# A change to a kernel

A Trainium2 kernel in raw Bass. Each change is traced through the code before it is run; then its result is given, and at the end why.

## The inputs

From the reference program:

~~~python
kernel_name = 'mk_seq_postln_d1_jaxref_r8_1719be'
_drawn_inputs = setup_inputs
def setup_inputs(seed: int=0):
    np.random.seed(seed)
    _w = jnp.asarray
    def _L0_attn_setup():
        import jax, jax.numpy as jnp
        import numpy as np
        import math
        N_HEADS = 16
        WINDOW_SIZE = 128
        DILATION = 4
        def _sparse_mask(S, window, dilation):
            i = jnp.arange(S)[:, None]
            j = jnp.arange(S)[None, :]
            win = (j <= i) & (j >= i - window + 1)
            base = i - window - dilation
            dil = (j <= base) & (jnp.mod(base - j, dilation) == 0)
            return win | dil
        key = jax.random.key(seed)
        k1, k2, k3 = jax.random.split(key, 3)
        B, S, D = (2, 256, 128)
        x = jax.random.normal(k1, (B, S, D), dtype=jnp.float32)
        qkv = 0.01 * jax.random.normal(k2, (3 * D, D), dtype=jnp.float32)
        wo = 0.01 * jax.random.normal(k3, (D, D), dtype=jnp.float32)
        return {'x': x, 'qkv': qkv, 'wo': wo}
    _L0_attn_in = _L0_attn_setup()
    def _L0_ffn_setup():
        import jax, jax.numpy as jnp
        import numpy as np
        NUM_EXPERTS = 8
        TOP_K = 2
        D = 128
        H = 4 * D
        B, S = (4, 256)
        key = jax.random.key(seed)
        ks = jax.random.split(key, 8)
        s = 0.02
        return {'x': jax.random.normal(ks[0], (B, S, D), dtype=jnp.float32), 'gate_w': jax.random.normal(ks[1], (NUM_EXPERTS, D), dtype=jnp.float32) * s, 'gate_b': jnp.zeros((NUM_EXPERTS,), dtype=jnp.float32), 'w1': jax.random.normal(ks[2], (NUM_EXPERTS, D, H), dtype=jnp.float32) * s, 'b1': jnp.zeros((NUM_EXPERTS, H), dtype=jnp.float32), 'w2': jax.random.normal(ks[3], (NUM_EXPERTS, H, D), dtype=jnp.float32) * s, 'b2': jnp.zeros((NUM_EXPERTS, D), dtype=jnp.float32)}
    _L0_ffn_in = _L0_ffn_setup()
    _d = {'L0_attn_x': _L0_attn_in['x'], 'L0_attn_qkv': _L0_attn_in['qkv'], 'L0_attn_wo': _L0_attn_in['wo'], 'L0_ffn_gate_w': _L0_ffn_in['gate_w'], 'L0_ffn_gate_b': _L0_ffn_in['gate_b'], 'L0_ffn_w1': _L0_ffn_in['w1'], 'L0_ffn_b1': _L0_ffn_in['b1'], 'L0_ffn_w2': _L0_ffn_in['w2'], 'L0_ffn_b2': _L0_ffn_in['b2']}
    _x0 = _d['L0_attn_x']
    _d['L0_attn_x'] = jax.random.normal(jax.random.fold_in(jax.random.key(seed), 1), (8, 512, 128), dtype=_x0.dtype)
    del _x0
    return _d
def setup_inputs(seed=0):
    import zlib
    import numpy as np
    out = dict(_drawn_inputs(seed))
    spreads = {'L0_ffn_gate_b': (0.0, 0.1), 'L0_ffn_b1': (0.0, 0.485), 'L0_ffn_b2': (0.0, 0.1)}
    factors = {'L0_attn_qkv': 8.0, 'L0_attn_wo': 8.0}
    for name, (base, spread) in spreads.items():
        noise = np.random.default_rng([zlib.crc32(name.encode()), seed]).standard_normal(out[name].shape)
        drawn = base * np.exp(spread * noise) if base else spread * noise
        out[name] = jnp.asarray(drawn.astype(out[name].dtype))
    for name, factor in factors.items():
        out[name] = (out[name] * factor).astype(out[name].dtype)
    return out
~~~

## The kernel

This version passes the check below. Parts that the changes do not touch are left out, as marked.

~~~python
from contextlib import ExitStack
import concourse.bass as bass
from concourse import mybir
FP32 = mybir.dt.float32
FP32R = mybir.dt.float32r
BF16 = mybir.dt.bfloat16
ALU = mybir.AluOpType
ACT = mybir.ActivationFunctionType
AX = mybir.AxisListType
B, S, D = 8, 512, 128
H, DH = 16, 8
P = 128
NB = S // P
TB = B * NB
WINDOW, DILATION = 128, 4
E, FH = 8, 512
NCH = FH // P
CH = E * NCH
# ... lines 19 to 21 left out
BELOW = -3e38
G = 4
UNITS = 4
SLOTS = G * UNITS
# ... lines 26 to 28 left out
VW = DH + 1
# ... lines 30 to 34 left out
NC3 = 3
PREP = [(0, "xT"), (2, "q"), (3, "k"), (10, "V")]
POST = [(4, "OA"), (6, "OB"), (7, "AT"), (8, "proj"), (12, "yT"), (14, "gate")]
MAXES = [(1, "m1"), (5, "m2"), (9, "m3"), (13, "m0")]
# ... lines 39 to 45 stand in the diff
def is_at(b, n):
    return isinstance(b, int) and b == n
def body_steps(b):
    return BODY_FIRST if is_at(b, 0) else BODY_LAST if is_at(b, B - 1) else BODY_MID
def in_body(b, name):
    k = [n for _, n in body_steps(b)].index(name) + 1
    if is_at(b, 0):
        return len(START) + k
    if is_at(b, B - 1):
# ... lines 55 to 60 stand in the diff
        return in_body(b, name)
    if is_at(b, B - 1):
        return BASE_TAIL + [n for _, n in POST].index(name) + 1
    return in_body(b + 1, name)
# ... lines 65 to 70 stand in the diff
        return 3 * B if is_at(f, B - 1) else 2 + 2 + 3 * f + 1
    k = 1 if name == "wT" else 2
    if is_at(f, 0):
        return k
    if is_at(f, 1):
        return 2 + k
    return 2 + 2 + 3 * (f - 2) + 1 + k
def build(nc, x, qkv, wo, gate_w, gate_b, w1, b1, w2, b2, maskq, maskk, stack_rows, ident, select, out):
    ctx = ExitStack()
    with ctx:
        def sb(name, shape, dt=FP32):
            return ctx.enter_context(nc.sbuf_tensor(name, shape, dt))
        def pb(name):
            return ctx.enter_context(nc.psum_tensor(name, [P, S], FP32))
        def sem(name):
            return ctx.enter_context(nc.semaphore(name))
        QS = sb("QS", [P, 2, H, S], FP32R)
        KS = sb("KS", [P, 2, UNITS, S], FP32R)
        split = sb("split", [P, 4, S], FP32R)
        PR = sb("PR", [P, 2, G, PW])
        VA = sb("VA", [P, 2, NB, H, 2 * VW])
        yT_all = sb("yT_all", [P, B, S])
        logits = sb("logits", [P, TB, E])
        w_all = sb("w_all", [P, TB, 2, E], FP32R)
        W1 = sb("W1", [P, E, FH])
        x_in = sb("x_in", [P, NB, D])
        y = sb("y", [P, NB, D])
        xT = sb("xT", [P, S])
# ... lines 99 to 101 left out
        mask_q = sb("mask_q", [P, S], BF16)
        mask_k = sb("mask_k", [P, S], BF16)
        idf = sb("idf", [P, P])
# ... lines 105 to 111 stand in the diff
        b1T = sb("b1T", [P, CH])
        b2s = sb("b2s", [2 * E, D])
        gbias = sb("gbias", [P, E])
        rank = sb("rank", [P, E])
        mx = sb("mx", [P, 2, NB, G])
        rec = sb("rec", [P, 2, NB, G, 2])
        stats = sb("stats", [P, NB, 6])
        mean_var = sb("mean_var", [P, NB, 2])
        var_eps = sb("var_eps", [P, NB])
# ... lines 121 to 126 stand in the diff
        ST = [pb(f"ST{i}") for i in range(3)]
        SM = [pb(f"SM{i}") for i in range(2)]
        OP = [pb(f"OP{i}") for i in range(2)]
        SIDE = pb("SIDE")
        HB = ST + [OP[1]]
        OE = SM
# ... lines 133 to 138 stand in the diff
        side_filled, side_drained = sem("side_filled"), sem("side_drained")
        hi_ready, scratch_in, stack_in, mrow_in = sem("hi_ready"), sem("scratch_in"), sem("stack_in"), sem("mrow_in")
        smax_filled, smax_read = sem("smax_filled"), sem("smax_read")
        st_filled, exp_done, masked, pv_done, o_copied = sem("st_filled"), sem("exp_done"), sem("masked"), sem("pv_done"), sem("o_copied")
        norm_step, ln_step, y_ready = sem("norm_step"), sem("ln_step"), sem("y_ready")
        gate_step, gexp_ready, gdiff_ready, kept = sem("gate_step"), sem("gexp_ready"), sem("gdiff_ready"), sem("kept")
        w1_split, w2_split, y_split = sem("w1_split"), sem("w2_split"), sem("y_split")
        h_filled, gelu_done, hhi_done, hlo_done = sem("h_filled"), sem("gelu_done"), sem("hhi_done"), sem("hlo_done")
        w2_done, wb_filled, wb_copied = sem("w2_done"), sem("wb_filled"), sem("wb_copied")
        scaled, added, ff_filled, ff_drained = sem("scaled"), sem("added"), sem("ff_filled"), sem("ff_drained")
        wtok_ready, ff_step, out_in = sem("wtok_ready"), sem("ff_step"), sem("out_in")
        sel_in, sel_ready = sem("sel_in"), sem("sel_ready")
        past_wait = sem("past_wait")
        var_ready, rstd_ready = sem("var_ready"), sem("rstd_ready")
        prf = PR[:, :, :, :].rearrange("p a g c -> p (a g c)")
        hf = [prf[:, S * i:S * (i + 1)] for i in range(4)]
        wb_sb = [prf[:, S * (4 + i):S * (5 + i)] for i in range(2)]
# ... lines 156 to 162 stand in the diff
        STACK_IN = 16 * 2 * G
        SCRATCH_IN = 16 * 6
# ... lines 165 to 174 left out
        def unit_of(b, p, s):
            return (b, p, s) if s < UNITS else (b + 1, 1 - p, s - UNITS)
# ... lines 177 to 188 stand in the diff
            sp.dma_start(b2s[E:2 * E, :], b2[:, :]).then_inc(mask_in, 16)
            sp.dma_start(gbias[:], gate_b.rearrange("(o e) -> o e", o=1).broadcast_to([P, E])).then_inc(mask_in, 16)
            sp.dma_start(select_in, select[:, :]).then_inc(sel_in, 16)
            sp.dma_start(y[:], x_v[0]).then_inc(xres_loaded, 16)
            def m_rows(b, p, s):
                sp.wait_ge(side_drained, side_of(f"m{s}", b))
                for g in range(G):
                    sp.dma_start(QS[32 * g + ROW_M:32 * g + ROW_M + 1, p, G * g + s, :].bitcast(FP32),
                                 m_row[g:g + 1, s % 2, :].bitcast(FP32)).then_inc(mrow_in, 16)
            def stacks(b, p):
                for j, name in enumerate("qk"):
                    sp.wait_ge(side_drained, side_of(name, b))
                    for t, lo in enumerate([(0, 0, 1), (0, 1, 0)][j]):
# ... lines 202 to 207 stand in the diff
                        dst = KS[rows, p, :, :] if j else QS[rows, p, 4 * g:4 * g + 4, :]
                        src = scratch[j].rearrange("(r h) c -> r h c", h=H)[:, 4 * g:4 * g + 4, :]
# ... lines 210 to 216 stand in the diff
            sp.dma_start(x_in[:], x_v[1]).then_inc(x_loaded, 16)
            m_rows(0, 0, 0)
            sp.wait_ge(sel_ready, 1)
            sp.dma_start(W1[:], w1.rearrange("e d f -> d e f")).then_inc(w1_in, 16)
            def body(b, p):
                m_rows(b, p, 1)
                if not is_at(b, B - 1):
                    if not is_at(b, 0):
                        sp.wait_ge(st_filled, b * (SLOTS * NC3))
# ... lines 226 to 228 left out
                    else:
                        sp.wait_ge(stack_in, STACK_IN)
# ... lines 231 to 236 stand in the diff
                if not is_at(b, B - 1):
                    sp.wait_ge(side_filled, side_of("xT", b + 1))
                    own_wait(nc.sync)
# ... lines 240 to 248 stand in the diff
            batches(sp, store)
            sp.wait_ge(out_in, 16 * (B + 1))
            sp.wait_ge(x_loaded, 16 * (B + 1))
            sp.wait_ge(scratch_in, B * SCRATCH_IN + 32)
        @block.gpsimd
        def _(pool):
# ... lines 255 to 261 stand in the diff
            nc.gpsimd.tensor_copy(sel[:].rearrange("j e p -> j (e p)"), select_in).then_inc(sel_ready, 1)
            def mask_own(b, s):
                pool.wait_ge(exp_done, (b * UNITS + s + 1) * (G * NC3))
# ... lines 265 to 272 left out
            def normalise(f):
                power(f)
                pool.wait_ge(rstd_ready, f + 1)
                own_wait(nc.gpsimd)
                for k in range(NB):
                    last = nc.gpsimd.tensor_scalar(y[:, k, :], y[:, k, :], mean_var[:, k, 0:1], rstd[:, k:k + 1],
                                                   ALU.subtract, ALU.mult)
                last.then_inc(y_ready, 1)
            def keep(f):
                pool.wait_ge(side_drained, side_of("yT", f))
                nc.gpsimd.tensor_copy(yT_all[:, bass.ds(f, 1), :].rearrange("p o c -> p (o c)"), T[:, :]).then_inc(kept, 1)
            def body(b, p):
# ... lines 285 to 288 left out
                mask_own(b, 2)
                if not is_at(b, 0):
# ... lines 291 to 298 stand in the diff
                    pool.wait_ge(ff_drained, ff_side_of("b2", f))
                else:
                    pool.wait_ge(added, f * E + e)
                nc.gpsimd.tensor_tensor(acc[p], acc[p], part[e % 2], ALU.add).then_inc(added, 1)
# ... lines 303 to 308 stand in the diff
            power(B - 1 + B)
        @block.scalar
        def _(act):
            def copy_side(dst, src, name, b, scale=None):
                act.wait_ge(side_filled, side_of(name, b))
                if scale is None:
                    return nc.scalar.copy(dst, src)
                return nc.scalar.mul(dst, src, scale)
            def evacuate(name, b, p):
                if name == "xT":
                    copy_side(xT[:], SIDE[:], name, b).then_inc(side_drained, 1)
                elif name in "qk":
                    if not is_at(b, 0):
                        act.wait_ge(scratch_in, b * SCRATCH_IN + 32)
                    copy_side(split[:, 2 * "qk".index(name), :], SIDE[:], name, b).then_inc(hi_ready, 1)
# ... lines 324 to 336 stand in the diff
                    if not (isinstance(u, int) and u < 2):
                        act.wait_ge(mrow_in, (u - 1) * (16 * G))
                    copy_side(m_row[:, s % 2, :], SIDE[0:G, :], name, b, -1.0).then_inc(side_drained, 1)
                elif name == "AT":
                    if not is_at(b, 0):
                        act.wait_ge(kept, b + 1)
# ... lines 343 to 369 stand in the diff
                    s, g = divmod(i, G)
                    u = b * UNITS + s
                    if g == 0 and not (isinstance(u, int) and u < 2):
                        act.wait_ge(pv_done, u - 1)
                    for c in range(NC3):
                        act.wait_ge(st_filled, b * (SLOTS * NC3) + i * NC3 + c + 1)
# ... lines 376 to 378 left out
                        if c == 1:
                            for name in [n for j, n in body_steps(b) if j == i]:
# ... lines 381 to 384 left out
                                else:
                                    evacuate(name, b - 1, 1 - p)
                    if i == 4 and not is_at(b, 0):
# ... lines 388 to 398 stand in the diff
            def hidden_hi(f, m):
                n = f * CH + m
# ... lines 401 to 403 left out
                nc.scalar.copy(KS[:, 0, m % 4, :], hf[m % 4]).then_inc(hhi_done, 1)
            def ff_body(f, p):
                for m in range(CH):
# ... lines 407 to 415 left out
                    if m % NCH == 1:
                        e = m // NCH
                        act.wait_ge(wb_filled, f * E + e + 1)
# ... lines 419 to 427 stand in the diff
        def _(dve):
            for e in range(E):
                nc.vector.memset(rank[:, e:e + 1], float(E - e))
# ... lines 431 to 443 stand in the diff
                def step(ins):
                    k[0] += 1
                    ins.then_inc(sem_, 1)
                    dve.wait_ge(sem_, before + k[0])
                    assert k[0] <= per
                return step
# ... lines 450 to 479 left out
            def post(name, b):
                dve.wait_ge(side_filled, side_of(name, b))
                if name in ("OA", "OB"):
                    half = "OA OB".split().index(name)
                    step = chain(norm_step, b * 2 + half, 1)
                    o = SIDE[:].rearrange("p (k g w) -> p k g w", k=NB, g=G)
                    step(nc.vector.reciprocal(rec[:, half], o[:, :, :, DH:2 * VW:VW]))
                    a = att[:].rearrange("p k (g s d) -> p k g s d", g=G, s=UNITS)
                    for t in range(2):
                        last = nc.vector.tensor_tensor(
                            a[:, :, :, 2 * half + t, :], o[:, :, :, VW * t:VW * t + DH],
                            rec[:, half, :, :, t].unsqueeze(3).broadcast_to([P, NB, G, DH]), ALU.mult)
                    last.then_inc(side_drained, 1)
                elif name == "proj":
                    step = chain(ln_step, b * 2, 2)
                    dve.wait_ge(xres_loaded, (b + 1) * 16)
                    last = nc.vector.tensor_tensor(y[:], SIDE[:].rearrange("p (k d) -> p k d", k=NB), y[:], ALU.add)
                    last.then_inc(side_drained, 1)
                    dve.wait_ge(side_drained, side_of(name, b))
                    bn_stats(y, step)
                    variance(step)
                elif name == "gate":
# ... lines 502 to 539 stand in the diff
                    for c in range(NC3):
                        maxima(0, 0, s, g, c)
            def body(b, p):
                for i in range(SLOTS):
                    s, g = divmod(i, G)
                    for c in range(NC3):
                        if not (is_at(b, B - 1) and s >= 2):
                            maxima(*unit_of(b, p, s + 2), g, c)
                        if c == 1:
                            for name in [n for j, n in body_steps(b) if j == i]:
                                if name in ("q", "k"):
# ... lines 551 to 582 stand in the diff
                if not (is_at(f, 0) and e < 2):
                    dve.wait_ge(added, f * E + e - 1)
                nc.vector.tensor_tensor(part[e % 2], OE[e % 2][:], wb_sb[e % 2], ALU.mult).then_inc(scaled, 1)
            def finish(f, p, steps):
                result = SIDE[:].rearrange("p (k d) -> p k d", k=NB)
                dst = out_sb[p].rearrange("p (k d) -> p k d", k=NB)
                step = chain(ff_step, f * 2 + min(steps), 2)
# ... lines 590 to 601 left out
                if 3 in steps:
                    last.then_inc(ff_drained, 1)
            def ff_body(f, p):
# ... lines 605 to 611 stand in the diff
                    if m % NCH == 3:
                        e = m // NCH - 1
                        if e >= 0:
# ... lines 615 to 620 stand in the diff
                        if m == 18:
                            dve.wait_ge(ff_filled, ff_side_of("wT", f))
                            take_w(f + 1)
                        if m == 26:
# ... lines 625 to 635 stand in the diff
        @block.tensor
        def _(pe):
            mm = nc.tensor.matmul
            def side(name, b):
                pe.wait_ge(side_drained, side_of(name, b) - 1)
            def blocks(k):
                return slice(k * P, (k + 1) * P)
            def side_step(name, b):
                side(name, b)
                if name == "xT":
                    pe.wait_ge(x_loaded, (b + 1) * 16)
                    for k in range(NB):
                        last = nc.tensor.transpose(SIDE[:, blocks(k)], x_in[:, k, :], idf[:])
                elif name in ("q", "k"):
                    last = mm(SIDE[:], WT[:, "qk".index(name), :], xT[:], start=True, stop=True)
# ... lines 651 to 656 stand in the diff
                    for k in range(NB):
                        last = nc.tensor.transpose(SIDE[0:G, blocks(k)], mx[:, s % 2, k, :], idf[:])
                elif name in ("OA", "OB"):
                    half = "OA OB".split().index(name)
                    pe.wait_ge(o_copied, b * 2 + half + 1)
# ... lines 662 to 699 left out
            def outputs(b, p, s, kb):
                pe.wait_ge(masked, (b * UNITS + s) * NB + kb + 1)
                if kb == 0:
                    if s == 0:
                        pe.wait_ge(side_drained, side_of("V", b))
                    if s % 2 == 0 and not is_at(b, 0):
                        pe.wait_ge(o_copied, b * 2 - 1 + s // 2)
                for g in range(G):
                    last = mm(OP[s // 2][32 * g:32 * g + 2 * VW, kb * P:S], VA[:, p, kb, G * g + s, :],
                              PR[:, s % 2, g, OFF[kb]:OFF[kb] + S - kb * P],
                              start=(s % 2 == 0 and kb == 0), stop=(s % 2 == 1 and kb == NB - 1), skip_group_check=True)
                if kb == NB - 1:
                    last.then_inc(pv_done, 1)
            def side_steps_of(b, i):
                for name in [n for j, n in body_steps(b) if j == i]:
                    if name in ("xT", "q", "k", "V", "m0"):
                        side_step(name, b + 1)
                    elif name[0] == "m":
# ... lines 718 to 740 stand in the diff
            def body(b, p):
                for i in range(SLOTS):
                    s, g = divmod(i, G)
                    if g == 0:
                        pe.wait_ge(mrow_in, (b * UNITS + s + 1) * (16 * G))
# ... lines 746 to 753 left out
                    if s:
                        outputs(b, p, s - 1, g)
# ... lines 756 to 767 stand in the diff
                last.then_inc(ff_filled, 1)
            def biases(f, p):
                pe.wait_ge(ff_drained, ff_side_of("b2", f) - 1)
                mm(SIDE[:], b2s[:], wT[:, p, :].bitcast(FP32), start=True, stop=True).then_inc(ff_filled, 1)
            def result(f, p):
                pe.wait_ge(ff_drained, ff_side_of("out", f) - 1)
# ... lines 774 to 777 left out
            def spread(f, p, e):
                if not (is_at(f, 0) and e == 0):
                    pe.wait_ge(wb_copied, f * E + e)
                mm(WB[:], sel[:, e, :], wT[:, p, :], start=True, stop=True).then_inc(wb_filled, 1)
            def first_product(f, p, m):
                e, c = divmod(m, NCH)
# ... lines 784 to 789 stand in the diff
                    pe.wait_ge(gelu_done, n - 3)
                for k, (a, b_) in enumerate(((0, 0), (0, 1), (1, 0))):
# ... lines 792 to 805 left out
            def ff_body(f, p):
                for m in range(CH):
                    if m % NCH == 0:
                        spread(f, p, m // NCH)
                    first_product(f, p, m)
                    if m >= LAG:
# ... lines 812 to 817 stand in the diff
                        if m == 20:
                            weights_T(f + 1, 1 - p)
                        if m == 24:
# ... lines 821 to 827 stand in the diff
            result(B - 1, 1)
def kernel(**inputs):
# ... lines 830 to 850 left out
    data.update(maskq=maskq, maskk=maskk, stack_rows=stack_rows, ident=ident, select=select)
# ... lines 852 to 859 left out
~~~

## The check

Each version is built for the chip and then run in the instruction-level simulator with its race detector on. The run must end, and the outputs must be finite and agree with the reference within bounds. A version can fail by a data race, a semaphore race, a deadlock, NaN or inf, wrong values, a read of memory that it has not written, or a refusal by the build. The simulator fills memory that was never written with NaN and refuses most reads of bytes that still belong to an earlier tile. The race detector takes semaphore waits and drains, with what follows from them, as order. Queue order serves between TensorE's matmuls and transposes, except in the row-tile case below; on another engine it does not order a compute instruction's write after an earlier compute instruction's read, whatever the distance. It also counts as data races, when nothing orders them, two engines on one PSUM bank and 32-partition quadrant, reads included; two matmuls from different row tiles of one tiling mode into one bank and quadrant; and two Pool instructions in which different Q7 cores both read or both write the same 16 partitions, the cores being counted from each operand's start partition. A wait on an engine's compute instruction covers its earlier compute instructions. Most reads of SBUF or PSUM bytes last written under another tensor's name are refused, padding included.

## Change 1, to the kernel above

~~~diff
--- before.py
+++ after.py
@@ -39,7 +39,7 @@
 BODY_FIRST = sorted(PREP + MAXES)
 BODY_MID = sorted(PREP + MAXES + POST)
 BODY_LAST = sorted(MAXES[:3] + POST)
-START = ["w0", "w1", "w2", "w3", "gw", "b1", "xT", "q", "k", "V", "m0"]
+START = ["w", "xT", "q", "k", "V", "gb", "m0"]
 BASE_MID = len(START) + len(BODY_FIRST)
 BASE_LAST = BASE_MID + len(BODY_MID) * (B - 2)
 BASE_TAIL = BASE_LAST + len(BODY_LAST)
@@ -55,6 +55,8 @@
         return BASE_LAST + k
     return BASE_MID + len(BODY_MID) * (b - 1) + k
 def side_of(name, b):
+    if name in ("w", "gb"):
+        return START.index(name) + 1
     if name in ("xT", "q", "k", "V", "m0"):
         return START.index(name) + 1 if is_at(b, 0) else in_body(b - 1, name)
     if name in ("m1", "m2", "m3"):
@@ -65,6 +67,14 @@
 FF_POST = [(10, "out")]
 FF_PREP = [(20, "wT"), (24, "b2")]
 FINISH_AT = [12, 13, 16, 17]
+FF_TAIL = [(2, "OA"), (4, "OB"), (6, "AT"), (8, "proj"), (15, "yT"), (17, "gate")]
+GATE_AT = [21, 23, 25, 29]
+GATE_EXP_AT = 26
+W1_AT = 8
+GATE_SLOTS = [12, 12, 12, 14]
+GATE_EXP_SLOT = 13
+GATES = [(0, (B - 2) * NB), ((B - 2) * NB, B * NB)]
+GATE_STEPS = [5, 3, 4, 8]
 LAG = 3
 def ff_side_of(name, f):
     if name == "out":
@@ -105,7 +115,7 @@
         idb = sb("idb", [P, P], BF16)
         sel = sb("sel", [2 * E, E, P], FP32R)
         wrows = W1[:, 4, :].rearrange("p (i d) -> p i d", i=4)
-        grows = W1[:, 6, 0:P]
+        gate_rows, b1_rows = W1[0:E, 6, 0:P], W1[0:CH, 7, 0:P]
         select_in = W1[0:2 * E, 0:2, :].rearrange("j a c -> j (a c)")
         WT = sb("WT", [P, 4, D])
         gwT = sb("gwT", [P, E])
@@ -121,6 +131,7 @@
         rstd = sb("rstd", [P, NB])
         minus_half = sb("minus_half", [P, NB])
         gs = sb("gs", [P, 8, TB])
+        gt = sb("gt", [P, 5, TB, E])
         w_tok = sb("w_tok", [P, NB, 2, E])
         wT = sb("wT", [2 * E, 2, S], FP32R)
         m_row = wT[0:G, :, :]
@@ -133,6 +144,7 @@
         WB = OP[0]
         scratch = nc.dram_tensor("scratch", [2, ROWS * H, S], FP32, kind="Internal").ap()
         const_in, mask_in, w1_in = sem("const_in"), sem("mask_in"), sem("w1_in")
+        gb_in, va_zero = sem("gb_in"), sem("va_zero")
         x_loaded, xres_loaded = sem("x_loaded"), sem("xres_loaded")
         w2_in = [sem(f"w2_in{e}") for e in range(E)]
         cleared_dve, cleared_pool, idb_ready = sem("cleared_dve"), sem("cleared_pool"), sem("idb_ready")
@@ -156,7 +168,7 @@
         part = [prf[:, S * (6 + i):S * (7 + i)] for i in range(2)]
         acc = [prf[:, S * (8 + i):S * (9 + i)] for i in range(2)]
         out_sb = [prf[:, S * (10 + i):S * (11 + i)] for i in range(2)]
-        W2 = [prf[:, S * (12 + e):S * (13 + e)].rearrange("p (c d) -> p c d", c=NCH) for e in range(E)]
+        W2 = [W1[:, e, :].rearrange("p (c d) -> p c d", c=NCH) for e in range(E)]
         block = ctx.enter_context(nc.Block())
         x_v = x.rearrange("b (k p) d -> b p k d", p=P)
         out_v = out.rearrange("b (k p) d -> b p k d", p=P)
@@ -177,12 +189,12 @@
         @block.sync
         def _(sp):
             sp.dma_start(idf[:], ident[:, :]).then_inc(const_in, 16)
+            sp.dma_start(x_in[:], x_v[0]).then_inc(x_loaded, 16)
             for i in range(3):
                 sp.dma_start(wrows[:, i, :], qkv[i * D:(i + 1) * D, :]).then_inc(const_in, 16)
             sp.dma_start(wrows[:, 3, :], wo[:, :]).then_inc(const_in, 16)
-            sp.dma_start(grows[0:E, :], gate_w[:, :]).then_inc(const_in, 16)
-            sp.dma_start(grows[32:64, :], b1.rearrange("e (c p) -> (e c) p", p=P)).then_inc(const_in, 16)
-            sp.dma_start(x_in[:], x_v[0]).then_inc(x_loaded, 16)
+            sp.dma_start(gate_rows, gate_w[:, :]).then_inc(gb_in, 16)
+            sp.dma_start(b1_rows, b1.rearrange("e (c p) -> (e c) p", p=P)).then_inc(gb_in, 16)
             sp.dma_start(mask_q[:], maskq[:, :]).then_inc(mask_in, 16)
             sp.dma_start(mask_k[:], maskk[:, :]).then_inc(mask_in, 16)
             sp.dma_start(b2s[0:E, :], b2[:, :]).then_inc(mask_in, 16)
@@ -202,6 +214,8 @@
                         sp.dma_start(scratch[j, P * t:P * (t + 1)],
                                      split[:, 2 * j + lo, :].bitcast(FP32)).then_inc(scratch_in, 16)
                 sp.wait_ge(scratch_in, (b + 1) * SCRATCH_IN + 32)
+                if is_at(b, 0):
+                    sp.wait_ge(cleared_dve, 1)
                 for j in range(2):
                     for g in range(G):
                         rows = slice(32 * g, 32 * g + ROWS)
@@ -210,7 +224,6 @@
                         sp.dma_start(dst.bitcast(FP32), src).then_inc(stack_in, 16)
             for j in range(2):
                 sp.dma_start(scratch[j, 3 * P:ROWS * H], stack_rows[j]).then_inc(scratch_in, 16)
-            sp.wait_ge(cleared_dve, 1)
             stacks(0, 0)
             sp.wait_ge(cleared_pool, 1)
             sp.wait_ge(side_filled, side_of("xT", 0))
@@ -231,6 +244,10 @@
                     stacks(b + 1, 1 - p)
                 m_rows(b, p, 2)
                 m_rows(b, p, 3)
+                if is_at(b, B - 1):
+                    for e in range(E):
+                        sp.wait_ge(w1_split, 2 * (e + 1))
+                        sp.dma_start(W2[e], w2[e].rearrange("(c p) d -> p c d", p=P)).then_inc(w2_in[e], 16)
                 if not is_at(b, 0):
                     sp.wait_ge(side_filled, side_of("yT", b - 1))
                     sp.dma_start(y[:], at_batch(x_v, b)).then_inc(xres_loaded, 16)
@@ -240,9 +257,6 @@
                     sp.dma_start(x_in[:], at_batch(x_v, (b + 2) % B)).then_inc(x_loaded, 16)
                     m_rows(b + 1, 1 - p, 0)
             batches(sp, body)
-            sp.wait_ge(pv_done, B * UNITS)
-            for e in range(E):
-                sp.dma_start(W2[e], w2[e].rearrange("(c p) d -> p c d", p=P)).then_inc(w2_in[e], 16)
             def store(f, p):
                 sp.wait_ge(ff_drained, ff_side_of("out", f))
                 sp.dma_start(at_batch(out_v, f), out_sb[p].rearrange("p (k d) -> p k d", k=NB)).then_inc(out_in, 16)
@@ -255,7 +269,11 @@
             nc.gpsimd.sem_inc(kept, 1)
             nc.gpsimd.sem_inc(out_in, 16)
             nc.gpsimd.memset(KS[:, 1].bitcast(FP32), 0.0)
-            nc.gpsimd.memset(VA[:], 0.0)
+            nc.gpsimd.memset(VA[:], 0.0).then_inc(va_zero, 1)
+            pool.wait_ge(va_zero, 1)
+            for p in range(2):
+                for t in range(2):
+                    nc.gpsimd.memset(VA[:, p, :, t::2, VW * t + DH:VW * (t + 1)], 1.0)
             nc.gpsimd.memset(minus_half[:], -0.5)
             nc.gpsimd.memset(QS[:, 1].bitcast(FP32), 0.0).then_inc(cleared_pool, 1)
             pool.wait_ge(sel_in, 16)
@@ -291,8 +309,6 @@
                     keep(b - 1)
                 mask_own(b, 3)
             batches(pool, body)
-            normalise(B - 1)
-            keep(B - 1)
             def add(f, p, e):
                 pool.wait_ge(scaled, f * E + e + 1)
                 if e == 0:
@@ -303,6 +319,10 @@
             def ff_body(f, p):
                 for e in range(E):
                     add(f, p, e)
+                    if is_at(f, 0) and e == 0:
+                        normalise(B - 1)
+                    if is_at(f, 0) and e == 2:
+                        keep(B - 1)
                     if e == 1 and not is_at(f, 0):
                         power(f - 1 + B)
             batches(pool, ff_body)
@@ -324,13 +344,15 @@
                 elif name == "V":
                     if is_at(b, 0):
                         act.wait_ge(cleared_pool, 1)
-                        act.wait_ge(cleared_dve, 1)
                     elif not is_at(b, 1):
                         act.wait_ge(pv_done, (b - 1) * UNITS)
                     src = SIDE[:].rearrange("p (k h t d) -> p k h t d", k=NB, t=2, d=DH)
                     for t in range(2):
                         last = copy_side(VA[:, p, :, t::2, VW * t:VW * t + DH], src[:, :, :, t, :], name, b)
                     last.then_inc(side_drained, 1)
+                elif name == "gb":
+                    copy_side(gwT[:], SIDE[:, 0:E], name, b)
+                    copy_side(b1T[:], SIDE[:, E:E + CH], name, b).then_inc(side_drained, 1)
                 elif name[0] == "m":
                     s = int(name[1])
                     u = b * UNITS + s
@@ -343,27 +365,20 @@
                     copy_side(T[:], SIDE[:], name, b).then_inc(side_drained, 1)
                 elif name == "yT":
                     copy_side(T[:], SIDE[:], name, b).then_inc(side_drained, 1)
-            def gate_exp():
-                act.wait_ge(gdiff_ready, 1)
-                nc.scalar.activation(gs[:, 5, :], gs[:, 4, :], ACT.Exp).then_inc(gexp_ready, 1)
+            def gate_exp(late):
+                blocks = slice(*GATES[late])
+                act.wait_ge(gdiff_ready, late + 1)
+                nc.scalar.activation(gs[:, 5, blocks], gs[:, 4, blocks], ACT.Exp).then_inc(gexp_ready, 1)
             def copy_o(b, half):
                 act.wait_ge(pv_done, b * UNITS + 2 * half + 2)
                 if not is_at(b, 0):
                     act.wait_ge(side_filled, side_of("OA" if half == 0 else "OB", b - 1))
                 nc.scalar.copy(O_sb[:, half, :], OP[half][:]).then_inc(o_copied, 1)
-            for i in range(4):
-                act.wait_ge(side_filled, i + 1)
-                src = SIDE[:, 0:D]
-                if i < 2:
-                    src = src.rearrange("p (h d) -> p d h", h=H)
-                    nc.scalar.copy(WT[:, i, :].rearrange("p (d h) -> p d h", h=H), src).then_inc(side_drained, 1)
-                else:
-                    nc.scalar.copy(WT[:, i, :], src).then_inc(side_drained, 1)
-            act.wait_ge(side_filled, 5)
-            nc.scalar.copy(gwT[:], SIDE[:, 0:E]).then_inc(side_drained, 1)
-            act.wait_ge(side_filled, 6)
-            nc.scalar.copy(b1T[:], SIDE[:, 0:CH]).then_inc(side_drained, 1)
-            for name in START[6:]:
+            act.wait_ge(side_filled, 1)
+            nc.scalar.copy(WT[:, 0:2, :].rearrange("p i (d h) -> p i d h", h=H),
+                           SIDE[:, 0:2 * D].rearrange("p (i h d) -> p i d h", i=2, h=H))
+            nc.scalar.copy(WT[:, 2:4, :], SIDE[:, 2 * D:4 * D].rearrange("p (i d) -> p i d", i=2)).then_inc(side_drained, 1)
+            for name in START[1:]:
                 evacuate(name, 0, 0)
             def body(b, p):
                 for i in range(SLOTS):
@@ -388,11 +403,9 @@
                         copy_o(b - 1, 1)
                     if i == 12:
                         copy_o(b, 0)
+                    if i == GATE_EXP_SLOT and is_at(b, B - 1):
+                        gate_exp(0)
             batches(act, body)
-            copy_o(B - 1, 1)
-            for _, name in POST:
-                evacuate(name, B - 1, 1)
-            gate_exp()
             def copy_wT(f, p):
                 act.wait_ge(ff_filled, ff_side_of("wT", f))
                 nc.scalar.copy(wT[:, p, :], SIDE[0:2 * E, :]).then_inc(ff_drained, 1)
@@ -419,9 +432,16 @@
                         if not (is_at(f, 0) and e < 2):
                             act.wait_ge(scaled, f * E + e - 1)
                         nc.scalar.copy(wb_sb[e % 2], WB[:]).then_inc(wb_copied, 1)
+                    if is_at(f, 0):
+                        for name in [n for j, n in FF_TAIL if j == m and n in ("AT", "yT")]:
+                            evacuate(name, B - 1, 1)
+                        if m == GATE_EXP_AT:
+                            gate_exp(1)
                     if m == 21 and not is_at(f, B - 1):
                         copy_wT(f + 1, 1 - p)
+            act.wait_ge(mrow_in, B * UNITS * (16 * G))
             copy_wT(0, 0)
+            copy_o(B - 1, 1)
             batches(act, ff_body)
             hidden_hi(B - 1, CH - 1)
         @block.vector
@@ -431,13 +451,8 @@
             nc.vector.memset(KS[:, 0].bitcast(FP32), 0.0)
             nc.vector.memset(OP[0][:], 0.0)
             nc.vector.memset(OP[1][:], 0.0)
-            nc.vector.memset(QS[:, 0].bitcast(FP32), 0.0)
-            dve.wait_ge(cleared_pool, 1)
-            for p in range(2):
-                for t in range(2):
-                    last = nc.vector.memset(VA[:, p, :, t::2, VW * t + DH:VW * (t + 1)], 1.0)
-            last.then_inc(cleared_dve, 1)
-            dve.wait_ge(const_in, 16 * 7)
+            nc.vector.memset(QS[:, 0, 0:8].bitcast(FP32), 0.0)
+            dve.wait_ge(const_in, 16 * 5)
             nc.vector.tensor_copy(idb[:], idf[:]).then_inc(idb_ready, 1)
             def chain(sem_, before, per):
                 k = [0]
@@ -502,38 +517,84 @@
                     nc.vector.tensor_tensor(
                         logits[:, bass.ds(b * NB, NB), :], SIDE[:, 0:NB * E].rearrange("p (k e) -> p k e", k=NB),
                         gbias[:, :].unsqueeze(1).broadcast_to([P, NB, E]), ALU.add).then_inc(side_drained, 1)
-            def gate():
-                step = chain(gate_step, 0, 20)
+            def gate(late, stage):
+                lo_, hi_ = GATES[late]
+                n = hi_ - lo_
+                step = chain(gate_step, late * sum(GATE_STEPS) + sum(GATE_STEPS[:stage]), GATE_STEPS[stage])
                 V = nc.vector
-                gt = [prf[:, S * 4 + TB * E * i:S * 4 + TB * E * (i + 1)].rearrange("p (k e) -> p k e", e=E) for i in range(5)]
-                wide = lambda a: a.unsqueeze(2).broadcast_to([P, TB, E])
-                ranks = rank[:, :].unsqueeze(1).broadcast_to([P, TB, E])
-                dve.wait_ge(side_drained, side_of("gate", B - 1))
-                dve.wait_ge(pv_done, B * UNITS)
-                step(V.tensor_reduce(gs[:, 0, :], logits[:], AX.X, ALU.max))
-                step(V.tensor_tensor(gt[0], logits[:], wide(gs[:, 0, :]), ALU.is_equal))
-                step(V.tensor_tensor(gt[1], gt[0], ranks, ALU.mult))
-                step(V.tensor_reduce(gs[:, 1, :], gt[1], AX.X, ALU.max))
-                step(V.tensor_tensor(gt[2], gt[1], wide(gs[:, 1, :]), ALU.is_equal))
-                step(V.tensor_scalar_mul(gt[1], gt[2], BELOW))
-                step(V.tensor_tensor(gt[0], gt[1], logits[:], ALU.add))
-                step(V.tensor_reduce(gs[:, 2, :], gt[0], AX.X, ALU.max))
-                V.tensor_tensor(gs[:, 4, :], gs[:, 2, :], gs[:, 0, :], ALU.subtract).then_inc(gdiff_ready, 1)
-                step(V.tensor_tensor(gt[1], gt[0], wide(gs[:, 2, :]), ALU.is_equal))
-                step(V.tensor_tensor(gt[3], gt[1], ranks, ALU.mult))
-                step(V.tensor_reduce(gs[:, 3, :], gt[3], AX.X, ALU.max))
-                step(V.tensor_tensor(gt[4], gt[3], wide(gs[:, 3, :]), ALU.is_equal))
-                dve.wait_ge(gexp_ready, 1)
-                step(V.tensor_scalar_add(gs[:, 6, :], gs[:, 5, :], 1.0))
-                step(V.reciprocal(gs[:, 7, :], gs[:, 6, :]))
-                step(V.tensor_tensor(gs[:, 6, :], gs[:, 5, :], gs[:, 7, :], ALU.mult))
-                step(V.tensor_tensor(gt[0], gt[2], wide(gs[:, 7, :]), ALU.mult))
-                step(V.tensor_tensor(gt[1], gt[4], wide(gs[:, 6, :]), ALU.mult))
-                step(V.tensor_tensor(gt[3], gt[0], gt[1], ALU.add))
-                step(V.tensor_copy(w_all[:, :, 0, :], gt[3]))
-                step(V.tensor_tensor(w_all[:, :, 1, :], gt[3], w_all[:, :, 0, :].bitcast(FP32), ALU.subtract))
+                logit, w = logits[:, lo_:hi_], w_all[:, lo_:hi_]
+                best, best_rank, second, second_rank, diff, ex, a, b_ = [gs[:, i, lo_:hi_] for i in range(8)]
+                t = [gt[:, i, lo_:hi_] for i in range(5)]
+                wide = lambda x_: x_.unsqueeze(2).broadcast_to([P, n, E])
+                ranks = rank[:, :].unsqueeze(1).broadcast_to([P, n, E])
+                if stage == 0:
+                    dve.wait_ge(side_drained, side_of("gate", B - 1 if late else B - 3))
+                    step(V.tensor_reduce(best, logit, AX.X, ALU.max))
+                    step(V.tensor_tensor(t[0], logit, wide(best), ALU.is_equal))
+                    step(V.tensor_tensor(t[1], t[0], ranks, ALU.mult))
+                    step(V.tensor_reduce(best_rank, t[1], AX.X, ALU.max))
+                    step(V.tensor_tensor(t[2], t[1], wide(best_rank), ALU.is_equal))
+                if stage == 1:
+                    step(V.tensor_scalar_mul(t[1], t[2], BELOW))
+                    step(V.tensor_tensor(t[0], t[1], logit, ALU.add))
+                    step(V.tensor_reduce(second, t[0], AX.X, ALU.max))
+                    V.tensor_tensor(diff, second, best, ALU.subtract).then_inc(gdiff_ready, 1)
+                if stage == 2:
+                    step(V.tensor_tensor(t[1], t[0], wide(second), ALU.is_equal))
+                    step(V.tensor_tensor(t[3], t[1], ranks, ALU.mult))
+                    step(V.tensor_reduce(second_rank, t[3], AX.X, ALU.max))
+                    step(V.tensor_tensor(t[4], t[3], wide(second_rank), ALU.is_equal))
+                if stage == 3:
+                    dve.wait_ge(gexp_ready, late + 1)
+                    step(V.tensor_scalar_add(a, ex, 1.0))
+                    step(V.reciprocal(b_, a))
+                    step(V.tensor_tensor(a, ex, b_, ALU.mult))
+                    step(V.tensor_tensor(t[0], t[2], wide(b_), ALU.mult))
+                    step(V.tensor_tensor(t[1], t[4], wide(a), ALU.mult))
+                    step(V.tensor_tensor(t[3], t[0], t[1], ALU.add))
+                    step(V.tensor_copy(w[:, :, 0, :], t[3]))
+                    step(V.tensor_tensor(w[:, :, 1, :], t[3], w[:, :, 0, :].bitcast(FP32), ALU.subtract))
+            def take_w(f):
+                dve.wait_ge(kept, f + 2)
+                nc.vector.tensor_copy(w_tok[:].rearrange("p k t e -> p (k t e)"),
+                                      w_all[:, bass.ds(f * NB, NB)].bitcast(FP32).rearrange("p k t e -> p (k t e)")).then_inc(wtok_ready, 1)
+            def yT_of(f):
+                return yT_all[:, bass.ds(f, 1), :].rearrange("p o c -> p (o c)")
+            def split_y(f, p):
+                nc.vector.tensor_copy(split[:, 2 * p, :], yT_of(f)).then_inc(y_split, 1)
+                dve.wait_ge(y_split, f * 2 + 1)
+                nc.vector.tensor_tensor(split[:, 2 * p + 1, :], yT_of(f), split[:, 2 * p, :].bitcast(FP32),
+                                        ALU.subtract).then_inc(y_split, 1)
+            def split_weights(j, e):
+                done = (w1_split, w2_split)[j]
+                w = W1[:, e, :]
+                nc.vector.tensor_copy(QS[:, j, 2 * e, :], w).then_inc(done, 1)
+                dve.wait_ge(done, 2 * e + 1)
+                nc.vector.tensor_tensor(QS[:, j, 2 * e + 1, :], w, QS[:, j, 2 * e, :].bitcast(FP32),
+                                        ALU.subtract).then_inc(done, 1)
+            def split_w1(e):
+                dve.wait_ge(w1_in, 16)
+                dve.wait_ge(st_filled, (B - 1) * (SLOTS * NC3))
+                split_weights(0, e)
+            def split_w2(e):
+                dve.wait_ge(w2_in[e], 16)
+                dve.wait_ge(st_filled, B * (SLOTS * NC3))
+                split_weights(1, e)
+            def prepare_experts(i):
+                if W1_AT <= i < W1_AT + E // 2:
+                    for e in range(2):
+                        split_w1(2 * (i - W1_AT) + e)
+                for stage in range(4):
+                    if GATE_SLOTS[stage] == i:
+                        gate(0, stage)
+                if i == SLOTS - 1:
+                    take_w(0)
+                    dve.wait_ge(scratch_in, B * SCRATCH_IN + 32)
+                    split_y(0, 0)
             low_part("q", 0)
+            nc.vector.memset(QS[:, 0, 8:12].bitcast(FP32), 0.0)
             low_part("k", 0)
+            nc.vector.memset(QS[:, 0, 12:16].bitcast(FP32), 0.0).then_inc(cleared_dve, 1)
             dve.wait_ge(mask_in, 16 * 5)
             for s in range(2):
                 for g in range(G):
@@ -551,32 +612,12 @@
                                     low_part(name, b + 1)
                                 elif name in ("OA", "OB", "proj", "gate"):
                                     post(name, b - 1)
+                    if is_at(b, B - 1):
+                        prepare_experts(i)
             batches(dve, body)
-            for name in ("OA", "OB", "proj", "gate"):
-                post(name, B - 1)
-            def take_w(f):
-                dve.wait_ge(kept, f + 2)
-                nc.vector.tensor_copy(w_tok[:].rearrange("p k t e -> p (k t e)"),
-                                      w_all[:, bass.ds(f * NB, NB)].bitcast(FP32).rearrange("p k t e -> p (k t e)")).then_inc(wtok_ready, 1)
-            def yT_of(f):
-                return yT_all[:, bass.ds(f, 1), :].rearrange("p o c -> p (o c)")
-            def split_y(f, p):
-                nc.vector.tensor_copy(split[:, 2 * p, :], yT_of(f)).then_inc(y_split, 1)
-                dve.wait_ge(y_split, f * 2 + 1)
-                nc.vector.tensor_tensor(split[:, 2 * p + 1, :], yT_of(f), split[:, 2 * p, :].bitcast(FP32),
-                                        ALU.subtract).then_inc(y_split, 1)
             def start_sum(f, p):
                 dve.wait_ge(ff_filled, ff_side_of("b2", f))
                 nc.vector.tensor_tensor(acc[p], SIDE[:], yT_of(f), ALU.add).then_inc(ff_drained, 1)
-            def split_w(e):
-                if e == 0:
-                    dve.wait_ge(w1_in, 16)
-                dve.wait_ge(w2_in[e], 16)
-                for j, w, done in ((0, W1[:, e, :], w1_split), (1, prf[:, S * (12 + e):S * (13 + e)], w2_split)):
-                    nc.vector.tensor_copy(QS[:, j, 2 * e, :], w).then_inc(done, 1)
-                    dve.wait_ge(done, 2 * e + 1)
-                    nc.vector.tensor_tensor(QS[:, j, 2 * e + 1, :], w, QS[:, j, 2 * e, :].bitcast(FP32),
-                                            ALU.subtract).then_inc(done, 1)
             def weigh(f, e):
                 dve.wait_ge(w2_done, f * CH + (e + 1) * NCH)
                 dve.wait_ge(wb_copied, f * E + e + 1)
@@ -605,7 +646,7 @@
                 for m in range(CH):
                     n = f * CH + m
                     if is_at(f, 0) and m % NCH == 0 and m // NCH + 1 < E:
-                        split_w(m // NCH + 1)
+                        split_w2(m // NCH + 1)
                     dve.wait_ge(hhi_done, n + 1)
                     nc.vector.tensor_tensor(KS[:, 1, m % 4, :], hf[m % 4], KS[:, 0, m % 4, :].bitcast(FP32),
                                             ALU.subtract).then_inc(hlo_done, 1)
@@ -615,6 +656,12 @@
                             weigh(f, e)
                         elif not is_at(f, 0):
                             weigh(f - 1, E - 1)
+                    if is_at(f, 0):
+                        for name in [n for j, n in FF_TAIL if j == m and n in ("OA", "OB", "proj", "gate")]:
+                            post(name, B - 1)
+                        for stage in range(4):
+                            if GATE_AT[stage] == m:
+                                gate(1, stage)
                     if m in FINISH_AT and not is_at(f, 0):
                         finish(f - 1, 1 - p, [FINISH_AT.index(m)])
                     if not is_at(f, B - 1):
@@ -625,11 +672,9 @@
                             start_sum(f + 1, 1 - p)
                         if m == 28:
                             split_y(f + 1, 1 - p)
-            gate()
-            take_w(0)
-            split_y(0, 0)
-            split_w(0)
+            dve.wait_ge(pv_done, B * UNITS - 1)
             start_sum(0, 0)
+            split_w2(0)
             batches(dve, ff_body)
             weigh(B - 1, E - 1)
             finish(B - 1, 1, [0, 1, 2, 3])
@@ -651,6 +696,10 @@
                 elif name == "V":
                     for k in range(NB):
                         last = mm(SIDE[:, blocks(k)], xT[:, blocks(k)], WT[:, 2, :], start=True, stop=True)
+                elif name == "gb":
+                    pe.wait_ge(gb_in, 16 * 2)
+                    nc.tensor.transpose(SIDE[:, 0:E], gate_rows, idf[0:E, 0:E])
+                    last = nc.tensor.transpose(SIDE[:, E:E + CH], b1_rows, idf[0:CH, 0:CH])
                 elif name[0] == "m":
                     s = int(name[1])
                     pe.wait_ge(smax_read, (b * UNITS + s + 1) * (G * NC3))
@@ -718,23 +767,19 @@
                         side_step(name, b)
                     else:
                         side_step(name, b - 1)
-            pe.wait_ge(const_in, 16 * 7)
+            pe.wait_ge(const_in, 16 * 5)
             for i in range(4):
-                if i:
-                    pe.wait_ge(side_drained, i)
-                nc.tensor.transpose(SIDE[:, 0:D], wrows[:, i, :], idf[:]).then_inc(side_filled, 1)
-            pe.wait_ge(side_drained, 4)
-            nc.tensor.transpose(SIDE[:, 0:E], grows[0:E, :], idf[0:E, 0:E]).then_inc(side_filled, 1)
-            pe.wait_ge(side_drained, 5)
-            nc.tensor.transpose(SIDE[:, 0:CH], grows[32:32 + CH, :], idf[32:32 + CH, 32:32 + CH]).then_inc(side_filled, 1)
-            for name in START[6:10]:
+                last = nc.tensor.transpose(SIDE[:, blocks(i)], wrows[:, i, :], idf[:])
+            last.then_inc(side_filled, 1)
+            for name in START[1:6]:
                 side_step(name, 0)
             pe.wait_ge(stack_in, STACK_IN)
             for s in range(2):
                 for g in range(G):
                     for c in range(NC3):
                         scores_for_max(0, 0, s, g, c)
-            side_step("m0", 0)
+                if s == 0:
+                    side_step("m0", 0)
             pe.wait_ge(mask_in, 16 * 5)
             pe.wait_ge(idb_ready, 1)
             pe.wait_ge(cleared_dve, 1)
@@ -756,12 +801,13 @@
                     elif not is_at(b, 0):
                         outputs(b - 1, 1 - p, UNITS - 1, g)
             batches(pe, body)
-            for kb in range(NB):
-                outputs(B - 1, 1, UNITS - 1, kb)
-            for _, name in POST:
-                side_step(name, B - 1)
             def weights_T(f, p):
-                pe.wait_ge(ff_drained, ff_side_of("wT", f) - 1)
+                if is_at(f, 0):
+                    pe.wait_ge(side_drained, BASE_TAIL)
+                else:
+                    pe.wait_ge(ff_drained, ff_side_of("wT", f) - 1)
+                if is_at(f, 1):
+                    pe.wait_ge(side_drained, side_of("gate", B - 1))
                 pe.wait_ge(wtok_ready, f + 1)
                 for k in range(NB):
                     last = nc.tensor.transpose(SIDE[0:2 * E, blocks(k)], w_tok[:, k].rearrange("p t e -> p (t e)"), idf[:])
@@ -784,6 +830,8 @@
                 n = f * CH + m
                 if m == 0:
                     pe.wait_ge(y_split, (f + 1) * 2)
+                if is_at(f, 0) and m == 3:
+                    pe.wait_ge(o_copied, B * 2)
                 if is_at(f, 0) and c == 0:
                     pe.wait_ge(w1_split, 2 * (e + 1))
                 if not (isinstance(n, int) and n < 4):
@@ -812,6 +860,11 @@
                         second_product(f, m - LAG)
                     elif not is_at(f, 0):
                         second_product(f - 1, CH + m - LAG)
+                    if is_at(f, 0):
+                        for name in [n for j, n in FF_TAIL if j == m]:
+                            if name == FF_TAIL[0][1]:
+                                pe.wait_ge(ff_drained, ff_side_of("b2", 0))
+                            side_step(name, B - 1)
                     if m == 10 and not is_at(f, 0):
                         result(f - 1, 1 - p)
                     if not is_at(f, B - 1):
@@ -821,7 +874,12 @@
                             biases(f + 1, 1 - p)
             weights_T(0, 0)
             biases(0, 0)
+            for kb in range(NB):
+                outputs(B - 1, 1, UNITS - 1, kb)
             pe.wait_ge(sel_ready, 1)
+            pe.wait_ge(o_copied, B * 2 - 1)
+            pe.wait_ge(exp_done, B * (SLOTS * NC3))
+            pe.wait_ge(smax_read, B * (SLOTS * NC3))
             batches(pe, ff_body)
             for m in range(CH - LAG, CH):
                 second_product(B - 1, m)
~~~

### Trace

1. Hunks in order.
- START becomes 7 names, and `side_of` accepts "w" and "gb".
- FF_TAIL and the gate tables are new.
- `grows` splits into W1 planes 6 and 7.
- `gt` (SBUF) is new, as are semaphores `gb_in` and `va_zero`.
- W2 moves from PR into W1.
- SP: x_in loads earlier, const_in now totals five, the cleared_dve wait moves into `stacks`, and the W2 loads move into the last body.
- Pool: it now writes VA's ones, and normalise/keep(B-1) move into FF.
- ACT: the weight copies merge, a gb branch appears, `gate_exp` is split, and the last evacuations move into FF.
- DVE: memsets are split, the gate is staged, w1 is split in the last body, and w2 and the posts fall in FF.
- PE: packed transposes, an earlier m0, the tail inside FF, and new waits.

2. Space. `gt` is 5·32·8·4 = 5120 bytes per partition. PW and lines 99 to 101 are left out. Old W2 needed prf of 20·512 elements, which suggests PW = 1280; T, att and O_sb suggest 8192 bytes. The sum then goes: QS 65536, KS 16384, split 8192, PR 40960, VA 9216, yT_all 16384, logits 1024, w_all 2048, W1 16384, x_in/y/xT 6144, three unseen 8192, masks 2048, idf/idb 768, sel 4096, WT 2048, small constants 736, mx through minus_half 560, gs 1024, gt 5120, w_tok 256, wT 4096. That is 211216. The Trainium skill gives about 208 KiB usable, so it fits with about 1,600 to spare on those sizes.

3. Start numbering. w=1, xT=2, q=3, k=4, V=5, gb=6, m0=7. PE runs `START[1:6]`, that is xT to gb, then m0. const_in gets idf, three qkv and wo: 80 = `16 * 5`. Does the w1 load overwrite gate_rows before gb reads them? `m_rows(0, 0, 0)` waits side_drained 7 before the W1 DMA, and 7 follows gb's drain at 6. select_in is protected by sel_ready.

4. gb operands. The transposes have K = 8 and K = 32, both from partition 0, into SIDE columns 0:8 and 8:40. Both are at row position 0, so no row-tile conflict arises in the bank; `gb_in, 16 * 2` covers both loads. ACT's merged copy has i, d, h as free dims on both sides and the same per-row permutation as before. "gb" in "qk" is false as a substring, so its own branch is reached.

5. Clears. Could a stack DMA land before a QS memset? DVE memsets KS plane 0, QS 0:8, 8:12, then 12:16 with cleared_dve; SP waits it just before the g loop at b = 0. Scratch copies alone precede it. DVE reaches the last memset after low_part("k"), whose side_drained SP needs anyway, so no cycle. VA: Pool zeros, waits va_zero, writes the ones, and cleared_pool comes later on Pool. ACT's V copy waits cleared_pool, and PE reads after V drains.

6. Early m0. PE waits smax_read 12 after twelve s=0 score chunks; DVE's maxima for s=0 need nothing later. It cannot lock.

7. QS plane 0 reuse in batch 7 (p=1). split_w1 runs at DVE slots 8 to 11, two experts each, covering 0..7. It waits `st_filled, (B - 1) * (SLOTS * NC3)` = 336, the end of batch 6's scores on PE, and w1_in. No stack or m0 row for batch 8 is issued. `s >= 2` excludes further plane-0 maxima. SP's W2[e] load waits w1_split 2(e+1), the second and last read of W1[:, e]. W2 is a view of W1, so the name stays the same. split_w2 waits w2_in[e] and st_filled 384, freeing plane 1.

8. SP cycle? In body 7 it stands on w1_split 16 after m_rows 3. DVE slot 8 also posts proj(6), needing xres_loaded 112, issued in SP's body 6. The x reload for batch 7 then follows and is needed only at FF m=8. No cycle.

9. Early gate, blocks 0 to 23 (batches 0 to 5). It waits side_drained of gate 5, posted in body 6. Stage counts 5, 3, 4, 8 equal the `step` calls. DVE slot 12 raises gdiff_ready 1, ACT slot 13 exponentiates, DVE slot 14 waits gexp_ready 1. ACT needs PE, kept 7 and mrow_in before that, and PE at 14 needs the yT drain from ACT's slot 12. take_w(0) at slot 15 waits kept 2, which keep(0) gave. split_y(0,0) waits scratch_in for all eight batches.

10. PR reuse. Halves are elements 0..5119 and 5120..10239. hf, wb_sb, part and acc occupy 0..5119, read by even units. start_sum writes acc[0] before the last unit's PV: is that a race? Unit 31 is odd and uses the upper half; `pv_done, B * UNITS - 1` = 31 covers unit 30. ACT waits pv_done 32 in copy_o before its Gelu. out_sb lies in the upper half but is written at f=1.

11. PSUM reuse. WB = OP[0]: o_copied 15 is waited. OP[1] = HB[3], first written at m=3: o_copied 16 is waited. ST: exp_done 384. SM: smax_read 32·12 = 384. SIDE: weights_T(0) waits BASE_TAIL, biases waits ff_drained 1, OA waits ff_drained 2, and weights_T(1) waits ff_drained 2 plus side_drained of gate 7. Every handover of the bank is closed.

12. wT aliases m_row. ACT waits mrow_in 2048, the total, before copy_wT(0,0). PE order is weights_T, biases, then outputs; ACT order is copy_wT, then copy_o. These agree.

13. Tail in FF, f=0. OA at m=2: PE waits only past drains. DVE at 2 needs hhi_done 3, at most PE m=3, which does not need OA drained. OB at 4 and AT at 6 follow likewise. ACT's AT needs kept 8, from keep(6). proj at 8; Pool does add 0 (scaled at DVE m=7), then normalise(7) after variance. yT at PE 15 waits its result. Does PE 15 feed add 0? No: weigh 0 needs w2_done 4, at PE m=6. keep(7) follows add 2, whose weigh at DVE 15 needs w2_done 12, at PE m=14. Gate at 17. No cycle.

14. Late gate. Stages at 21 and 23 raise gdiff_ready 2; ACT m=26 answers; DVE m=29 waits gexp_ready 2. Its columns 24..31 are first taken by take_w(6), in f=5. gt and gs columns differ from the early pass. mean_var for finish(0) is rewritten after DVE waited gate 7's side_filled, which follows y_ready, so Pool's reads are ordered.

15. T and kept. yT's ACT copy follows proj's read through side_filled, and keep(7) reads T with no later writer. take_w(7) waits kept 9 before batch 7's yT_all is used.

16. Weighing. No fault was found in the printed lines; own_wait, power and second_product are unseen. The riskiest access is acc[0] inside PR while the last unit is pending, closed by `dve.wait_ge(pv_done, B * UNITS - 1)`; next is SBUF headroom. The forecast is a pass.

Verdict before the run: it passes the check (chance of passing: 82 in 100).

### Result

The version passed the check.

## Why change 1 passed

A near version failed with a data race:

~~~text
PsumBankConflict: PSUM bank conflict (core 0): PE WRITE(SIDE) and the earlier PE WRITE(SIDE) both use PSUM bank 7, partitions 0-31, and nothing orders them: the earlier instruction is PE instruction #15 and engine PE is only synchronized with PE instructions through #14. PSUM collision: two Tensor Engine matmuls from different row tiles (stationary operands at SBUF partitions 0 and 32, tiling mode 32x128) write the same PSUM bank quadrant (partitions 0-127 and 0-127) without ordering. The PE array runs different row tiles of one tiling mode concurrently; on trn2 this is NRT error 1004 (PSUM_COLLISION) at 4 or more fp32 columns per matmul and silently wrong sums at 1-2 columns.
[cut]
~~~

From that version to this one:

~~~diff
--- before.py
+++ after.py
@@ -116,5 +116,5 @@
         sel = sb("sel", [2 * E, E, P], FP32R)
         wrows = W1[:, 4, :].rearrange("p (i d) -> p i d", i=4)
-        grows = W1[:, 6, 0:P]
+        gate_rows, b1_rows = W1[0:E, 6, 0:P], W1[0:CH, 7, 0:P]
         select_in = W1[0:2 * E, 0:2, :].rearrange("j a c -> j (a c)")
         WT = sb("WT", [P, 4, D])
@@ -194,6 +194,6 @@
                 sp.dma_start(wrows[:, i, :], qkv[i * D:(i + 1) * D, :]).then_inc(const_in, 16)
             sp.dma_start(wrows[:, 3, :], wo[:, :]).then_inc(const_in, 16)
-            sp.dma_start(grows[0:E, :], gate_w[:, :]).then_inc(gb_in, 16)
-            sp.dma_start(grows[32:64, :], b1.rearrange("e (c p) -> (e c) p", p=P)).then_inc(gb_in, 16)
+            sp.dma_start(gate_rows, gate_w[:, :]).then_inc(gb_in, 16)
+            sp.dma_start(b1_rows, b1.rearrange("e (c p) -> (e c) p", p=P)).then_inc(gb_in, 16)
             sp.dma_start(mask_q[:], maskq[:, :]).then_inc(mask_in, 16)
             sp.dma_start(mask_k[:], maskk[:, :]).then_inc(mask_in, 16)
@@ -699,6 +699,6 @@
                 elif name == "gb":
                     pe.wait_ge(gb_in, 16 * 2)
-                    nc.tensor.transpose(SIDE[:, 0:E], grows[0:E, :], idf[0:E, 0:E])
-                    last = nc.tensor.transpose(SIDE[:, E:E + CH], grows[32:32 + CH, :], idf[32:32 + CH, 32:32 + CH])
+                    nc.tensor.transpose(SIDE[:, 0:E], gate_rows, idf[0:E, 0:E])
+                    last = nc.tensor.transpose(SIDE[:, E:E + CH], b1_rows, idf[0:CH, 0:CH])
                 elif name[0] == "m":
                     s = int(name[1])
~~~

The riskiest edit puts both "gb" transposes into SIDE under one fill, with nothing between them. The passing kernel also read b1 rows from partitions 32 to 63, but `pe.wait_ge(side_drained, 5)` stood between the two, so ACT had drained the first.

The near version dropped that wait and kept `grows[32:32 + CH, :]`. Its operands started at partitions 0 and 32, as the message says: "stationary operands at SBUF partitions 0 and 32, tiling mode 32x128", both writing SIDE, bank 7. The pair is these two transposes: "w" (4), "xT" (4), "q", "k" and "V" (4) issue 14 PE instructions before them, which makes the first "gb" transpose the message's #15, and no other printed transpose starts at partition 32.

Here `gate_rows, b1_rows = W1[0:E, 6, 0:P], W1[0:CH, 7, 0:P]` starts both at partition 0, and `idf[0:CH, 0:CH]` follows. Both use row tile 0, where TensorE queue order serves. Separate W1 planes let both loads share partitions.

The deciding rule is in the message and the Trainium skill's PSUM page: different row tiles of one tiling mode must not write one bank and quadrant unordered. Disjoint columns (0:8 and 8:40) do not help. At 8 and 32 columns the message's error 1004 applies on a chip; not run there.

The trace in hindsight. The forecast was right. Step 4 decided it: "Both are at row position 0, so no row-tile conflict arises in the bank", which is exactly what the near version lacked. Recounted: the SBUF sum comes to 211216 bytes on the sizes that step 2 assumed; mrow_in 2048, st_filled 336 and 384, kept 8 and 9, and o_copied 15 and 16 all agree with the code.

Step 2 rested on an inferred PW and on lines 99 to 101. Steps 5 and 6 rested on the left-out bodies of `low_part` and `maxima`, and step 13 partly on where `hidden_hi` is called. The pass settles the space doubt for the build and the ordering doubts for the simulator.

To carry over. When TensorE steps that a drain wait kept apart are packed into one PSUM bank, check the start partition of each stationary operand. Small-K operands in different row tiles of one tiling mode need an order between them when they write one bank and quadrant, even if their output columns are disjoint.
